# A change to a kernel

A Trainium2 kernel in Tile. Each change is traced through the code before it is run; then its result is given, and at the end why.

## The inputs

From the reference program:

~~~python
kernel_name = 'mk_conv_preact_d2_conv_nhwc64_970ad4'
~~~

The reference program's inputs, by name, type and shape:

~~~text
x: float32 [1, 512, 512, 64]
L0_conv_src_mask: int32 [1, 512]
L0_conv_norm_scale: float32 [64]
L0_conv_norm_bias: float32 [64]
L0_conv_Wl: float32 [64, 128]
L0_conv_bl: float32 [128]
L0_conv_Wr: float32 [64, 128]
L0_conv_br: float32 [128]
L0_conv_Wlg: float32 [64, 128]
L0_conv_blg: float32 [128]
L0_conv_Wrg: float32 [64, 128]
L0_conv_brg: float32 [128]
L0_conv_Wog: float32 [64, 128]
L0_conv_bog: float32 [128]
L0_conv_out_norm_scale: float32 [128]
L0_conv_out_norm_bias: float32 [128]
L0_conv_Wo: float32 [128, 64]
L0_conv_bo: float32 [64]
L1_conv_src_mask: int32 [1, 512]
L1_conv_norm_scale: float32 [64]
L1_conv_norm_bias: float32 [64]
L1_conv_Wl: float32 [64, 128]
L1_conv_bl: float32 [128]
L1_conv_Wr: float32 [64, 128]
L1_conv_br: float32 [128]
L1_conv_Wlg: float32 [64, 128]
L1_conv_blg: float32 [128]
L1_conv_Wrg: float32 [64, 128]
L1_conv_brg: float32 [128]
L1_conv_Wog: float32 [64, 128]
L1_conv_bog: float32 [128]
L1_conv_out_norm_scale: float32 [128]
L1_conv_out_norm_bias: float32 [128]
L1_conv_Wo: float32 [128, 64]
L1_conv_bo: float32 [64]
~~~

## The kernel

This version passes the check below. Parts that the changes do not touch are left out, as marked.

~~~python
from contextlib import ExitStack
import concourse.bass as bass
import concourse.tile as tile
from concourse import mybir
from concourse._compat import with_exitstack
from concourse.masks import make_identity
F32 = mybir.dt.float32
I32 = mybir.dt.int32
AF = mybir.ActivationFunctionType
ALU = mybir.AluOpType
AX = mybir.AxisListType
PSUM = bass.MemoryType.PSUM
DRAM = bass.MemoryType.DRAM
P = 128
# ... lines 15 to 28 stand in the diff
_NAMES = [
    "src_mask", "norm_scale", "norm_bias", "Wl", "bl", "Wr", "br", "Wlg", "blg", "Wrg", "brg",
    "Wog", "bog", "out_norm_scale", "out_norm_bias", "Wo", "bo",
]
def col(v: bass.AP) -> bass.AP:
    return v.rearrange("(p o) -> p o", o=1)
def row(v: bass.AP) -> bass.AP:
    return v.rearrange("(o n) -> o n", o=1)
def mid(v: bass.AP, n: int) -> bass.AP:
    p, c = v.shape
    return v.unsqueeze(1).broadcast_to([p, n, c])
# ... lines 40 to 57 stand in the diff
    tc: tile.TileContext,
    x: bass.AP,
    layers: list,
    out: bass.AP,
):
    nc = tc.nc
    _, L, _, D = x.shape
# ... lines 65 to 72 stand in the diff
    ps2 = ctx.enter_context(tc.tile_pool(name="ps2", bufs=2, space=PSUM))
    first = ctx.enter_context(ExitStack())
# ... lines 75 to 89 stand in the diff
    nc.vector.tensor_reduce(pair, same.rearrange("p (g t) -> p g t", t=2), AX.X, ALU.add)
    nc.vector.tensor_scalar(
        same.rearrange("p (g t) -> p g t", t=2), last(pair, 2), 1.0 / (2.0 * L * L), None, ALU.mult
    )
    def one_bank():
        return ps.tile([P, 512], F32, tag="ps", name="bank")
    def two_banks():
        return ps2.tile([P, 1024], F32, tag="ps2", name="banks")
    def rsqrt(o: bass.AP, v: bass.AP, vec=nc.vector, e=nc.vector):
# ... lines 99 to 110 left out
        e.tensor_scalar(t, t, 5.0, None, ALU.add)
        e.tensor_tensor(o, o, t, ALU.mult)
        e.tensor_tensor(t, o, o, ALU.mult)
        e.tensor_tensor(t, t, v, ALU.mult)
        e.tensor_scalar(t, t, -27.0 / 1024.0, 0.5625, ALU.mult, ALU.add)
# ... lines 116 to 122 stand in the diff
        r, at = {}, 0
        for nm, n in PARTS:
            r[nm] = pack[:, at : at + n]
            at += n
        return r
    def runs(n0: int, n1: int):
        n = n0
        while n < n1:
            r, k = divmod(n, NEAR)
            m = min(NEAR - k, n1 - n)
            yield n - n0, r, k, m
            n += m
    def strided(v: bass.AP, at: int, *dims) -> bass.AP:
        return bass.AP(tensor=v.tensor, offset=v.offset + at, ap=[list(d) for d in dims])
    def fetch_layer(i: int, w: dict, tmp) -> dict:
        def new(nm: str, shape: list, dt=F32):
            f[nm] = tmp.tile(shape, dt, name=f"{nm}_{i}")
            return f[nm]
        f = {}
        load = nc.scalar.dma_start
# ... lines 143 to 151 left out
        new("brow", [1, 5 * H])
        for n, nm in enumerate(("r", "rg", "l", "lg", "og")):
            load(f["brow"][:, n * H : (n + 1) * H], row(w[f"b{nm}"]))
        load(new("osc", [H, 1]), col(w["out_norm_scale"]))
        load(new("obr", [H, 1]), col(w["out_norm_bias"]))
# ... lines 157 to 167 stand in the diff
    def solve_layer(i: int, f: dict, r: dict, tmp, half: bass.AP):
        raw, brow = f["raw"], f["brow"]
        nc.vector.tensor_scalar(brow, brow, 1.0 / D, None, ALU.mult)
        hb = tmp.tile([P, P], F32, tag="hb", name=f"hb{i}")
# ... lines 172 to 174 left out
        for nm, lo, hi in (("right", 0, 2), ("left", 2, 4), ("gate", 4, 5)):
            lo, hi = lo * H, hi * H
# ... lines 177 to 194 left out
        nc.vector.tensor_tensor(r["ob"], f["obr"], inv, ALU.mult)
        nc.vector.tensor_scalar(r["Wo"], f["wo"], osc, None, ALU.mult)
        pb = one_bank()
        nc.tensor.matmul(pb[:, :D], lhsT=ones_row, rhs=f["bo"], start=True, stop=True)
        add = r["add"].rearrange("p (t c) -> p t c", c=D)
        nc.vector.tensor_copy(add[:, 0, :], pb[:, :D])
# ... lines 201 to 220 stand in the diff
        nc.vector.tensor_tensor(near, near, last(mq, NEAR), ALU.mult)
    def shifted(i: int, r: dict, tmp):
        add = r["add"].rearrange("p (t c) -> p t c", c=D)
        if i == 0:
            bias = tmp.tile([P, G], F32, name="bias")
# ... lines 226 to 229 left out
            spread(shift, bias)
        op = ALU.add if i else ALU.subtract
        nc.vector.tensor_tensor(add[:, 0, :], add[:, 0, :], shift, op)
        nc.vector.tensor_copy(add[:, 1, :], add[:, 0, :])
    def spread(o: bass.AP, v: bass.AP):
# ... lines 235 to 243 stand in the diff
        rsqrt(ga, ve)
        nc.vector.scalar_tensor_tensor(gb, mean, -1.0, ga, ALU.mult, ALU.mult)
    def input_stats(meanwhile):
        flat = x.rearrange("h w c -> (h w) c").rearrange("(p n) c -> p n c", p=P)
        per = L * L // P
        nt = min(128, per)
        n_t = per // nt
        with tc.tile_pool(name="gnx", bufs=3) as gx, tc.tile_pool(name="gns", bufs=1) as gs:
            st = gs.tile([P, G, n_t, 6], F32, name="gn_st")
# ... lines 253 to 291 left out
    class InOrder:
        def __init__(self, engine):
            self.engine = engine
# ... lines 295 to 297 left out
    class en:
        tensor, vector, scalar, gpsimd, sync = map(
            InOrder, (nc.tensor, nc.vector, nc.scalar, nc.gpsimd, nc.sync)
# ... lines 301 to 318 stand in the diff
                at, q0, q1 = r * (L + 1) + k - WIN, 0, P
                pieces = []
# ... lines 321 to 334 stand in the diff
                    if g0 < g1:
                        en.sync.dma_start(
                            z[q : q + 1, g0 * D : g1 * D],
                            strided(src, a * D, (D, 1), (1, (g1 - g0) * D)),
                        )
# ... lines 340 to 349 left out
    def transposed(u: Unit):
        if u.near is None and u.at > NU:
            u.pt = [two_banks().rearrange("c (n x) -> c n x", n=2)[:, :, : JU // 2 * S]]
            halves = [u.pt[0][:, n] for n in range(2)]
        else:
            halves = [one_bank()[:, : JU // 2 * S] for n in range(2)]
            u.pt = [h.unsqueeze(1) for h in halves]
# ... lines 357 to 468 stand in the diff
            en.vector.tensor_scalar(
                v[:, :ni].rearrange("p (k t) -> p k t", t=2), sti[:, : ni // 2, 2::3],
                1.0 / D, LN_EPS, ALU.mult, ALU.add,
            )
# ... lines 473 to 605 stand in the diff
            return [d[t] for d in (units, lefts) if t in d]
        loads, affines, inners = {}, {}, {}
        count = [1, 1, 2, 1, 2, 1, 1, 2, 1, 1, 1, 0, 1, 1, 0, 0]
        ahead = {}
        done = -4 - NU
# ... lines 611 to 614 left out
        for t in range(n_chunks * NU):
            for u in inputs(t):
                loads.setdefault(ahead[t] - 2, []).append(u)
                affines.setdefault(ahead[t], []).append(u)
                inners.setdefault(ahead[t] + 1, []).append((t, u))
        early = [u for t in sorted(loads) for u in loads[t] if u.near is None and u.at < 7]
# ... lines 621 to 627 stand in the diff
            for u in loads.get(t, []):
                if u not in early:
                    load(src, u)
# ... lines 631 to 648 stand in the diff
                affine(u, en.vector if u.at < NU + 4 else en.gpsimd)
            if t % 4 == 0 and t > NU:
                then_affine = affines.pop(t + 1, [])
            todo = []
            for at, u in inners.get(t, []):
                key = (at + 1) // 4
                if key not in sti:
                    sti[key] = sm.tile([P, 3 * NB // 4, 6], F32, tag="sti", name="sti", bufs=3), []
                st, us = sti[key]
                n = len(us) * (JU // 2)
# ... lines 659 to 684 stand in the diff
                inner_stats(*v)
            if t - 1 in outs:
                end(dst, outs[t - 1], w)
            if stats and t - 2 in outs:
                sums(outs[t - 2], t - 2 == first_t, t - 2 == last_t)
            if t % 4 == 0:
                st, us = sti.pop((t + 4) // 4, (None, []))
                so, os = sto or (None, [])
                sto = None
                for u in then_affine:
                    affine(u, en.gpsimd)
                then_affine = []
                if us or os:
                    solve(w, us, os, st, so)
# ... lines 699 to 705 stand in the diff
        def tile(self, shape: list, dtype, name: str, tag: str = None) -> bass.AP:
            n = shape[1] * (shape[2] if len(shape) > 2 else 1)
            v = self.t[:, self.at : self.at + n]
            self.at += n
            return v.rearrange("p (i c) -> p i c", i=shape[1]) if len(shape) > 2 else v
# ... lines 711 to 727 stand in the diff
        var = sm.tile([P, D], F32, tag="t_var", name="t_var")
        nc.vector.tensor_tensor(var, ev[:, :D], ev[:, :D], ALU.mult)
        nc.vector.tensor_tensor(var, ev[:, D:], var, ALU.subtract)
        nc.vector.tensor_scalar(var, var, 0.0, None, ALU.max)
        group_affine(ev[:, :D], var, sm)
# ... lines 733 to 743 stand in the diff
        def meanwhile(t: int):
            if t in (7, 11):
                i = int(t == 11)
# ... lines 747 to 774 stand in the diff
    wk = ctx.enter_context(tc.tile_pool(name="wk", bufs=3))
    onp = ctx.enter_context(tc.tile_pool(name="onp", bufs=1))
    gp = ctx.enter_context(tc.tile_pool(name="gp", bufs=1))
    next(one, None)
    nc.sync.dma_start(pack, spare)
    mid_stats(Slices(onp.tile([P, JU, H], F32, tag="on", name="on")))
# ... lines 781 to 805 left out
~~~

## The check

Each version is built for the chip and then run in the instruction-level simulator with its race detector on. The run must end, and the outputs must be finite and agree with the reference within bounds. A version can fail by a data race, a semaphore race, a deadlock, NaN or inf, wrong values, a read of memory that it has not written, or a refusal by the build. The simulator fills memory that was never written with NaN and refuses most reads of bytes that still belong to an earlier tile. Tile gives a tile its slot at its first write; tiles of one tag take their slots in the order in which the code first writes them, while other ready work may be reordered; a deadlock over slots is found when the kernel is built.

## Change 1, to the kernel above

~~~diff
--- before.py
+++ after.py
@@ -15,14 +15,18 @@
 WIN = 4
 NEAR = 2 * WIN + 1
 S = 64
+R4 = 4
 JC = 128
-JW = 16
+JW = 24
 JU = 8
-JQ = 4
 NU = JC // JU
+SUB = 4
+LATE = 4
+STEP = P - 2 * WIN
+AW = S + 3 * WIN
 HB = 8
-HA = 16
-NA = 3
+HA = 8
+NA = 4
 NB = 32
 GN_EPS = 1e-5
 LN_EPS = 1e-6
@@ -40,18 +44,46 @@
 def last(v: bass.AP, n: int) -> bass.AP:
     p, c = v.shape
     return v.unsqueeze(2).broadcast_to([p, c, n])
-class Block:
-    def __init__(self, s: int, lo: int, hi: int):
-        self.s, self.lo, self.hi, self.m = s, lo, hi, hi - lo
-def row_blocks(n: int) -> list:
-    step = S - 2 * WIN
-    starts = list(range(0, n - S, step)) + [n - S]
-    blocks, done = [], 0
-    for s in starts:
-        hi = S if s + S == n else S - WIN
-        blocks.append(Block(s, done - s, hi))
-        done = s + hi
-    return sorted(blocks, key=lambda b: b.m)
+class Chunk:
+    def __init__(self, c: int, n: int):
+        per = n // JC
+        whole = (n // STEP) * per
+        self.c, self.odd = c, c % 2
+        self.b, cc = divmod(c, per) if c < whole else (n // STEP, 0)
+        self.row = STEP * self.b
+        self.tail = c == whole
+        rows = n - self.row
+        self.place = (JC - JW) * self.odd
+        if self.tail:
+            self.groups = [(self.row, JC * q) for q in range(P // rows)]
+            spans = [(q * rows // R4, WIN // R4, rows // R4) for q in range(P // rows)]
+        else:
+            self.groups = [(self.row + 32 * r, JC * cc) for r in range(4)]
+            spans = [(0, WIN // R4 if self.b else 0, (P - WIN) // R4)]
+        self.rows = rows if self.tail else P
+        self.wide = R4 * sum(hi - lo for _, lo, hi in spans)
+        self.at = self.place + (JC - self.wide) * self.odd
+        subs = [(k + self.odd) % SUB for k in range(SUB)]
+        self.subs = subs
+        self.steps = [(s, g) for s in subs for g in range(4)]
+        if self.odd:
+            self.steps[-4:] = [(0, g) for g in (3, 2, 0, 1)]
+        self.units, col = [], self.at
+        for q, (base, lo, hi) in enumerate(spans):
+            i = lo
+            while i < hi:
+                ni = 1 if col % JU or i + 1 == hi else 2
+                self.units.append((col, ni, base + i, R4 * i, q if self.tail else cc))
+                col += ni * R4
+                i += ni
+        first = self.place + (JC - JW if not self.odd else 0)
+        def turn(u):
+            if self.tail:
+                return 0
+            if not self.odd:
+                return 0 if u[1] == 1 else 1 if u[0] >= first else 2
+            return 3 if JC <= u[0] < JC + JU else 0
+        self.units.sort(key=lambda u: (turn(u), u[0]))
 @with_exitstack
 def tile_two_banded_layers(
     ctx: ExitStack,
@@ -65,8 +97,8 @@
     H = layers[0]["Wl"].shape[1]
     x, out = x[0], out[0]
     G = D // 2
-    blocks = row_blocks(L)
-    LH = L // 2
+    chunks = [Chunk(c, L) for c in range(L // STEP * (L // JC) + 1)]
+    n_blocks = chunks[-1].b + 1
     const = ctx.enter_context(tc.tile_pool(name="const", bufs=1))
     sm = ctx.enter_context(tc.tile_pool(name="sm", bufs=2))
     dram = ctx.enter_context(tc.tile_pool(name="dram", bufs=1, space=DRAM))
@@ -75,15 +107,9 @@
     ps = first.enter_context(tc.tile_pool(name="ps", bufs=3, space=PSUM))
     psa = first.enter_context(tc.tile_pool(name="psa", bufs=1, space=PSUM))
     mid_x = dram.tile([L, L, D], F32, name="mid_x")
-    slab = S * (S + 2 * WIN) * HA
-    size = H // HA * slab
-    left_of = dram.tile([len(blocks), size], F32, name="left_of")
+    left_of = dram.tile([n_blocks, P, H * AW], F32, name="left_of")
     ident = const.tile([P, P], F32, name="ident")
     make_identity(nc, ident)
-    all_ones = const.tile([P, P], F32, name="all_ones")
-    nc.vector.memset(all_ones, 1.0)
-    ones_row = const.tile([1, P], F32, name="ones_row")
-    nc.vector.memset(ones_row, 1.0)
     same = const.tile([P, D], F32, name="same")
     nc.vector.tensor_tensor(same, ident[:, :D], ident[:, D:], ALU.add)
     pair = const.tile([P, G], F32, name="pair")
@@ -116,7 +142,7 @@
         e.tensor_tensor(o, o, t, ALU.mult)
     PARTS = (
         ("right", 2 * H), ("left", 2 * H), ("gate", H), ("Wo", D), ("ob", 1), ("add", 2 * D),
-        ("m", LH), ("m2", LH), ("near", NEAR * JQ),
+        ("m", L // JC), ("m2", L // JC), ("near", NEAR * R4),
     )
     n_pack = sum(n for _, n in PARTS)
     def views(pack: bass.AP) -> dict:
@@ -157,11 +183,11 @@
         load(new("wo", [H, D]), w["Wo"])
         load(new("bo", [1, D]), row(w["bo"]))
         load(new("mi", [1, L], I32), w["src_mask"])
-        load(new("mq", [P, JQ], I32), w["src_mask"][0].rearrange("(q r) -> q r", r=JQ))
-        nc.gpsimd.memset(new("ci", [P, JQ, NEAR], I32), 0)
-        load(f["ci"][1 : P - 1], strided(w["src_mask"], JQ - WIN, (JQ, P - 2), (1, JQ), (1, NEAR)))
+        load(new("mq", [P, R4], I32), w["src_mask"][0].rearrange("(q r) -> q r", r=R4))
+        nc.gpsimd.memset(new("ci", [P, R4, NEAR], I32), 0)
+        load(f["ci"][1 : P - 1], strided(w["src_mask"], R4 - WIN, (R4, P - 2), (1, R4), (1, NEAR)))
         m = w["src_mask"]
-        for r in range(JQ):
+        for r in range(R4):
             load(f["ci"][:1, r, WIN - r :], m[:, : NEAR - WIN + r])
             load(f["ci"][P - 1 :, r, : NEAR - 1 - r], m[:, L - NEAR + 1 + r :])
         return f
@@ -201,20 +227,21 @@
         mf = tmp.tile([1, L], F32, tag="mf", name=f"mf{i}")
         nc.vector.tensor_copy(mf, f["mi"])
         pm = one_bank()
-        nc.tensor.matmul(pm[:, :L], lhsT=ones_row, rhs=mf, start=True, stop=True)
-        for e in range(2):
-            part = slice(e * S, (e + 1) * S)
-            for o in range(2):
-                to = r["m"][part].rearrange("p (c n o k) -> p o c n k", n=JC // 4, o=2, k=2)[:, o]
-                of = pm[part, e * LH : (e + 1) * LH].rearrange(
-                    "p (c n k o) -> p o c n k", n=JC // 4, o=2, k=2
-                )[:, o]
-                q = JW // 4
-                nc.vector.tensor_copy(to[:, :, :q], of[:, :, JC // 4 - q :])
-                nc.vector.tensor_copy(to[:, :, q:], of[:, :, : JC // 4 - q])
+        mt = tmp.tile([1, L], F32, tag="mt", name=f"mt{i}")
+        nc.vector.tensor_copy(
+            mt.rearrange("o (n t k) -> o n t k", t=2, k=2),
+            mf.rearrange("o (n k t) -> o n t k", t=2, k=2),
+        )
+        for q in range(L // JC):
+            nc.tensor.matmul(
+                pm[:, q : q + 1], lhsT=mt[:, q * JC : (q + 1) * JC], rhs=ones_row[:, :1],
+                start=True, stop=True,
+            )
+        nc.vector.tensor_copy(r["m"], pm[:, : L // JC])
         nc.vector.tensor_tensor(r["m2"], r["m"], r["m"], ALU.mult)
+        nc.vector.tensor_scalar(r["m2"], r["m2"], 1.0 / H, None, ALU.mult)
         nc.vector.tensor_copy(r["near"].rearrange("p (r k) -> p r k", k=NEAR), f["ci"])
-        mq = tmp.tile([P, JQ], F32, tag="mqf", name=f"mqf{i}")
+        mq = tmp.tile([P, R4], F32, tag="mqf", name=f"mqf{i}")
         nc.vector.tensor_copy(mq, f["mq"])
         nc.vector.tensor_tensor(mq, mq, mq, ALU.mult)
         near = r["near"].rearrange("p (r k) -> p r k", k=NEAR)
@@ -235,9 +262,6 @@
         nc.vector.tensor_copy(o.rearrange("p (g t) -> p g t", t=2), last(v, 2))
     ga = const.tile([P, D], F32, name="ga")
     gb = const.tile([P, D], F32, name="gb")
-    shift = const.tile([P, D], F32, name="shift")
-    total = const.tile([P, G], F32, name="total")
-    fewer = const.tile([P, 2 * D], F32, name="fewer")
     def group_affine(mean: bass.AP, var: bass.AP, pool):
         ve = pool.tile([P, D], F32, name="g_ve")
         nc.vector.tensor_scalar(ve, var, GN_EPS, None, ALU.add)
@@ -301,18 +325,22 @@
         )
     zp = ctx.enter_context(tc.tile_pool(name="zp", bufs=12))
     class Unit:
-        def __init__(self, at: int, blk: Block = None, j: int = 0, near: int = None):
-            self.at, self.blk, self.j, self.near = at, blk, j, near
+        def __init__(self, at: int, group: tuple = None, s: int = 0, r: int = 0, near=None):
+            self.at, self.group, self.s, self.r, self.near = at, group, s, r, near
     def load(src: bass.AP, u: Unit):
         u.z = zp.tile([P, JU, D], F32, tag="z", name="z")
         if u.near is None:
-            rows = slice(u.blk.s, u.blk.s + S)
-            for e, j in enumerate((u.j, LH + u.j)):
-                en.sync.dma_start(u.z[e * S : (e + 1) * S], src[rows, j : j + JU, :])
+            i, j = u.group
+            en.sync.dma_start(
+                u.z.rearrange("p j c -> p (j c)"),
+                strided(
+                    src, (i * L + j + 32 * u.s) * D, (L * D, 32), (JU * D, 4), (1, JU * D)
+                ),
+            )
             return
         spans = [(0, u.near, u.near + JU)]
-        if u.near + JU > NEAR * JQ:
-            spans = [(o, u.near, u.near + JQ) for o in range(0, JU, JQ)]
+        if u.near + JU > NEAR * R4:
+            spans = [(o, u.near, u.near + R4) for o in range(0, JU, R4)]
         for o0, n0, n1 in spans:
             for o, r, k, m in runs(n0, n1):
                 z = u.z[:, o0 + o : o0 + o + m, :].rearrange("q m c -> q (m c)")
@@ -321,14 +349,14 @@
                 if r == 0 and k < WIN:
                     q0, g = 1, min(m, WIN - k)
                     pieces = [(0, 0, g, 0), (0, g, m, at + g)]
-                if r == JQ - 1 and k + m > WIN + 1:
+                if r == R4 - 1 and k + m > WIN + 1:
                     q1, g = P - 1, max(0, WIN + 1 - k)
-                    end = (P - 1) * JQ * (L + 1) + at
+                    end = (P - 1) * R4 * (L + 1) + at
                     pieces = [(P - 1, 0, g, end), (P - 1, g, m, L * L - m)]
                 en.sync.dma_start(
                     z[q0:q1],
                     strided(
-                        src, (q0 * JQ * (L + 1) + at) * D, (JQ * (L + 1) * D, q1 - q0), (1, m * D)
+                        src, (q0 * R4 * (L + 1) + at) * D, (R4 * (L + 1) * D, q1 - q0), (1, m * D)
                     ),
                 )
                 for q, g0, g1, a in pieces:
@@ -357,112 +385,152 @@
         for k in range(JU // 2):
             for n in range(2):
                 part = slice(n * S, (n + 1) * S)
+                o = halves[n][:, k * S : (k + 1) * S]
+                if u.near is None:
+                    o = halves[n].rearrange("c (i k g) -> c k i g", i=16, k=4)[:, k]
                 en.tensor.transpose(
-                    halves[n][:, k * S : (k + 1) * S],
-                    u.z[part, 2 * k : 2 * k + 2, :].rearrange("p j c -> p (j c)"),
+                    o, u.z[part, 2 * k : 2 * k + 2, :].rearrange("p j c -> p (j c)"),
                     ident[part, part],
                 )
     def kept(u: Unit):
-        u.t = ztp.tile([P, JU // 2, P], F32, tag="zT", name="zT")
-        to = u.t.rearrange("c k (n p) -> c n k p", n=2)
+        if u.near is None:
+            if u.r == 0:
+                zT[u.at // 4] = ztp.tile([P, 4, 512], F32, tag="zT", name="zT")
+            u.t = zT[u.at // 4][:, u.r]
+            to = u.t.rearrange("c (n x) -> c n x", n=2)
+        else:
+            u.t = ztg.tile([P, 512], F32, tag="zg", name="zn")
+            to = u.t.rearrange("c (k n p) -> c n k p", n=2, p=S)
         for n, pt in enumerate(u.pt):
-            en.scalar.activation(
-                to[:, n : n + pt.shape[1]], pt.rearrange("c n (k p) -> c n k p", p=S),
-                AF.Identity, bias=1.0,
-            )
+            v = pt if u.near is None else pt.rearrange("c n (k p) -> c n k p", p=S)
+            en.scalar.activation(to[:, n : n + pt.shape[1]], v, AF.Identity, bias=1.0)
         if u.near is None:
-            en.sync.dma_start(later[u.at], u.t)
-    def place(k: int, e: int) -> int:
-        return k // 2 * 4 + 2 * e + k % 2
-    def projected(u: Unit, q: int, w: bass.AP):
-        pr = two_banks().rearrange("p (e k h) -> p e k h", e=2, k=JQ // 2)
-        for k in range(JQ // 2):
+            en.sync.dma_start(later[u.at // NU][:, u.s, u.r * 512 : (u.r + 1) * 512], u.t)
+    def projected(of, q: int, w: bass.AP):
+        pr = two_banks().rearrange("p (e k h) -> p e k h", e=2, k=2)
+        for k in range(2):
             for e in range(2):
                 part = slice(e * D, (e + 1) * D)
                 en.tensor.matmul(
-                    pr[:, e, k, :], lhsT=u.t[part, q // 2 + k, :], rhs=w[part],
-                    start=True, stop=True,
+                    pr[:, e, k, :], lhsT=of(part, 2 * q + k), rhs=w[part], start=True, stop=True
                 )
         return pr
-    def right(u: Unit, q: int, w: dict):
-        pr = projected(u, q, w["right"]).rearrange("p e k h -> p (e k) h")
-        sg = wk.tile([P, JQ, H], F32, tag="sg", name="sg", bufs=2)
+    class Right:
+        def __init__(self, n: int, g: int, at: int):
+            self.n, self.g, self.at = n, g, at
+    def right(u: Right, q: int, w: dict):
+        t = zT[u.n].rearrange("c r (i k g) -> c k g (r i)", k=4, g=4)
+        pr = projected(lambda part, k: t[part, k, u.g], q, w["right"])
+        pr = pr.rearrange("p e k h -> p (e k) h")
+        sg = wk.tile([P, 4, H], F32, tag="sg", name="sg", bufs=2)
         en.scalar.activation(sg, pr[:, :, H:], AF.Sigmoid)
         en.vector.tensor_tensor(
-            RO[:, :, u.c + q : u.c + q + JQ, :],
+            RO[:, :, u.at + 4 * q : u.at + 4 * q + 4, :],
             pr[:, :, :H].rearrange("p j (h t) -> p h j t", t=2),
             sg.rearrange("p j (h t) -> p h j t", t=2), ALU.mult,
         )
     def left(u: Unit, q: int, w: dict):
-        n0 = u.near + q
-        pr = projected(u, q, w["left"])
-        sg = wk.tile([P, JQ, H], F32, tag="sg", name="sg", bufs=2)
-        sl = sg.rearrange("p j h -> p (j h)").rearrange("p (s j x) -> p s j x", j=JQ, x=HA)
-        sv = sl.rearrange("p s (k e) x -> p e k s x", e=2)
-        for e in range(2):
-            en.scalar.activation(
-                sv[:, e], pr[:, e, :, H:].rearrange("p k (s x) -> p k s x", x=HA), AF.Sigmoid
-            )
-        near = w["near"][:, n0 : n0 + JQ].unsqueeze(1).unsqueeze(3)
-        en.gpsimd.tensor_tensor(sl, sl, near.broadcast_to([P, H // HA, JQ, HA]), ALU.mult)
+        n0 = u.near + 4 * q
+        pr = projected(
+            lambda part, k: u.t[part].rearrange("c (k p) -> c k p", p=P)[:, k], q, w["left"]
+        )
+        sg = wk.tile([P, 4, H], F32, tag="sg", name="sg", bufs=2)
+        en.scalar.activation(sg, pr.rearrange("p e k h -> p (e k) h")[:, :, H:], AF.Sigmoid)
+        sg = sg.rearrange("p (e k) h -> p e k h", e=2)
+        near = w["near"][:, n0 : n0 + 4].rearrange("p (k e) -> p e k", e=2).unsqueeze(3)
+        en.gpsimd.tensor_tensor(sg, sg, near.broadcast_to([P, 2, 2, H]), ALU.mult)
+        side = RO[:, :, JC + 32 : JC + 32 + NEAR * R4 // 2 * 2, :].rearrange("p h j t -> p h (j t)")
+        side = side.rearrange("p h (t n) -> p h t n", t=2)
         for e in range(2):
             en.vector.tensor_tensor(
-                sv[:, e], pr[:, e, :, :H].rearrange("p k (s x) -> p k s x", x=HA), sv[:, e],
-                ALU.mult,
+                side[:, :, :, n0 + e : n0 + 4 : 2].rearrange("p h t k -> p k h t"),
+                pr[:, e, :, :H].rearrange("p k (h t) -> p k h t", t=2),
+                sg[:, e].rearrange("p k (h t) -> p k h t", t=2), ALU.mult,
             )
-        for o, r, k, m in runs(n0, n0 + JQ):
-            for n, b in enumerate(blocks):
-                q0 = b.s // JQ
-                at = n * size + (r * (S + 2 * WIN + 1) + k) * HA
-                en.sync.dma_start(
-                    strided(
-                        left_of, at, (JQ * (S + 2 * WIN + 1) * HA, S // JQ), (slab, H // HA),
-                        (1, m * HA),
-                    ),
-                    sl[q0 : q0 + S // JQ, :, o : o + m, :].rearrange("q s j x -> q s (j x)"),
-                )
-    def take_left(n: int, h: int) -> bass.AP:
-        A = lp.tile([P, S, HA], F32, tag="A", name="A")
-        at = n * size + h * slab + WIN * HA
+        for r in range(R4):
+            if not n0 < NEAR * (r + 1) <= n0 + 4:
+                continue
+            for q0, nq, row, a in spots:
+                for t in range(2):
+                    en.sync.dma_start(
+                        strided(
+                            left_of, ((row + r) * H + t) * AW + a + r,
+                            (R4 * H * AW + R4, nq), (2 * AW, H // 2), (1, NEAR),
+                        ),
+                        side[q0 : q0 + nq, :, t, NEAR * r : NEAR * (r + 1)],
+                    )
+    spots = []
+    for b in range(n_blocks - 1):
         for e in range(2):
-            en.sync.dma_start(
-                A[e * S : (e + 1) * S].rearrange("p i h -> p (i h)"),
-                strided(left_of, at, ((S + 2 * WIN) * HA, S), (1, S * HA)),
-            )
+            spots.append(((STEP * b + e * S) // R4, S // R4, b * P + e * S, WIN * e))
+    tail = chunks[-1]
+    for q in range(len(tail.groups)):
+        spots.append((
+            tail.row // R4, tail.rows // R4, tail.b * P + q * tail.rows,
+            q * tail.rows % S // tail.rows * (tail.rows + WIN),
+        ))
+    def take_left(c: int, h: int) -> bass.AP:
+        A = lp.tile([P, HA, AW], F32, tag="A", name="A")
+        en.sync.dma_start(
+            A.rearrange("p h a -> p (h a)"),
+            left_of[chunks[c].b][:, h * HA * AW : (h + 1) * HA * AW],
+        )
         return A
-    def mix(c: int, A: bass.AP, h0: int):
-        j0 = c % 2 * (JC - JW)
-        R = RO[:, :, j0 : j0 + JC, :]
-        pb = two_banks()
-        ph = pb.rearrange("i (h j) -> i h j", j=JC)
-        for turn in range(2):
-            for h in range(HB // 2):
+    def mix(c: Chunk, A: bass.AP, h0: int):
+        W = c.wide
+        m1 = W // 2 if c.tail else S
+        m0 = W // 2 if c.tail else W - S + 2 * WIN
+        v = m0 + m1 - W
+        n = HB if HB * m0 <= 512 else HB // 2
+        for h1 in range(h0, h0 + HB, n):
+            pb = two_banks()
+            ph = [
+                pb[:, e * 512 : e * 512 + n * m].rearrange("j (h w) -> j h w", w=m)
+                for e, m in enumerate((m0, m1))
+            ]
+            for h in range(n):
                 for e in range(2):
-                    part = slice(e * S, (e + 1) * S)
-                    hh = (turn ^ e) * (HB // 2) + h
+                    part, o = slice(e * S, (e + 1) * S), ph[e][:, h]
+                    a = A[part, h1 % HA + h]
+                    if c.tail:
+                        rhs = a[:, : 2 * (c.rows + WIN)].rearrange("p (q x) -> p q x", q=2)
+                        rhs = rhs[:, :, 2 * WIN : c.rows + WIN]
+                        o = o.rearrange("j (q x) -> j q x", q=2)
+                    else:
+                        rhs = a[:, WIN : WIN + m1] if e else a[:, S + 2 * WIN - m0 : S + 2 * WIN]
                     en.tensor.matmul(
-                        ph[part, hh, :], lhsT=A[part, :, h0 % HA + hh],
-                        rhs=R[part, (h0 + hh) // 2, :, hh % 2],
+                        o, lhsT=RO[part, (h1 + h) // 2, c.place : c.place + JC, h % 2], rhs=rhs,
                         start=True, stop=True,
                     )
-        q = HB // 4
-        for n in range(2):
-            o = R[:, h0 // 2 + n * q : h0 // 2 + (n + 1) * q]
-            v = pb.rearrange("i (h t j) -> i h j t", t=2, j=JC)[:, n * q : (n + 1) * q]
-            if n == 0:
-                en.scalar.copy(o, v)
-            else:
-                en.vector.tensor_copy(o, v)
+            o = RO[:, h1 // 2 : (h1 + n) // 2, c.at : c.at + W, :]
+            x, y = (p.rearrange("j (h t) w -> j h w t", t=2) for p in ph)
+            en.scalar.copy(o[:, :, : m0 - v], x[:, :, : m0 - v])
+            en.vector.tensor_copy(o[:, :, m0:], y[:, :, v:])
+            if v:
+                en.vector.tensor_tensor(
+                    o[:, :, m0 - v : m0], x[:, :, m0 - v :], y[:, :, :v], ALU.add
+                )
     class Out:
-        def __init__(self, blk: Block, u: Unit, m: int):
-            self.blk, self.at, self.j, self.c, self.m = blk, u.at, u.j, u.c, m
+        def __init__(self, c: Chunk, unit: tuple):
+            self.chunk = c
+            self.c, self.ni, self.i4, i, self.m = unit
+            row, self.j = c.groups[self.m] if c.tail else c.groups[0]
+            self.row, self.n_looks = row + i, 2 * self.ni
+            self.k = c.units.index(unit)
+            self.last = self.k == len(c.units) - 1
     def out_stats(o: Out, st: bass.AP, k: int):
         en.vector.bn_stats(
             st[:, k, :],
             RO[:, :, o.c + 2 * k : o.c + 2 * k + 2, :].rearrange("p h j t -> p h t j"),
         )
     def solve(w: dict, ins: list, outs: list, sti, sto):
-        ni, no = len(ins) * JU, len(outs) * JU
+        ni, no = len(ins) * JU, R4 * sum(o.ni for o in outs)
+        spans = []
+        for o in outs:
+            n = R4 * o.ni
+            if spans and spans[-1][0] == o.m:
+                n += spans.pop()[1]
+            spans.append((o.m, n))
         v = sm.tile([P, 3 * NB], F32, tag="var", name="var", bufs=1)[:, : ni + no]
         r = sm.tile([P, 3 * NB], F32, tag="rs", name="rs", bufs=3)[:, : ni + no]
         if ni:
@@ -473,133 +541,154 @@
             for n, u in enumerate(ins):
                 u.rs = r[:, n * JU : (n + 1) * JU]
         if no:
-            js = slice(outs[0].m, outs[0].m + no)
-            vo = v[:, ni:]
-            en.vector.scalar_tensor_tensor(
-                vo.rearrange("p (k t) -> p k t", t=2), sto[:, :, 2::3], 1.0 / H,
-                w["m2"][:, js].rearrange("p (k t) -> p k t", t=2), ALU.mult, ALU.mult,
-            )
-            en.vector.tensor_scalar(vo, vo, LN_EPS, None, ALU.add)
-            nm = sm.tile([P, NB], F32, tag="nm", name="nm")[:, :no]
+            at = 0
+            for m, n in spans:
+                en.vector.tensor_scalar(
+                    v[:, ni + at : ni + at + n].rearrange("p (k t) -> p k t", t=2),
+                    sto[:, at // 2 : (at + n) // 2, 2::3],
+                    w["m2"][:, m : m + 1], LN_EPS, ALU.mult, ALU.add,
+                )
+                at += n
+            nm = sm.tile([P, NB + R4], F32, tag="nm", name="nm")[:, :no]
             en.vector.tensor_scalar(
-                nm.rearrange("p (k t) -> p k t", t=2), sto[:, :, 1::3], -1.0, None, ALU.mult
+                nm.rearrange("p (k t) -> p k t", t=2), sto[:, : no // 2, 1::3], -1.0, None,
+                ALU.mult,
             )
         rsqrt(r, v, en.vector, en.gpsimd)
         if no:
             ro = r[:, ni:]
-            en.gpsimd.tensor_tensor(ro, ro, w["m"][:, js], ALU.mult)
+            at = 0
+            for m, n in spans:
+                en.gpsimd.tensor_scalar(
+                    ro[:, at : at + n], ro[:, at : at + n], w["m"][:, m : m + 1], None, ALU.mult
+                )
+                at += n
             en.gpsimd.tensor_tensor(nm, nm, ro, ALU.mult)
-            for n, o in enumerate(outs):
-                o.rs, o.nm = ro[:, n * JU : (n + 1) * JU], nm[:, n * JU : (n + 1) * JU]
+            at = 0
+            for o in outs:
+                n = R4 * o.ni
+                o.rs, o.nm = ro[:, at : at + n], nm[:, at : at + n]
+                at += n
     def norm(o: Out):
         o.on = onp.tile([P, JU, H], F32, tag="on", name="on")
-        for j in range(JU):
+        for j in range(R4 * o.ni):
             en.scalar.activation(
                 o.on[:, j, :].rearrange("p (h t) -> p h t", t=2), RO[:, :, o.c + j, :],
                 AF.Identity, bias=o.nm[:, j : j + 1], scale=o.rs[:, j : j + 1],
             )
     def recall(o: Out):
-        o.t = ztg.tile([P, JU // 2, P], F32, tag="zg", name="zg")
-        en.sync.dma_start(o.t, later[o.at])
+        t = ztg.tile([P, 512], F32, tag="zg", name="zg")
+        o.t = t[:, : 256 * o.ni].rearrange("c (s x) -> c s x", s=SUB)
+        en.sync.dma_start(o.t, later[o.chunk.c][:, :, o.i4 * S : (o.i4 + o.ni) * S])
     def gates(o: Out, w: dict):
-        b = o.blk
-        n = 2 * JQ * b.m
-        pgs = [one_bank()[:, :n].rearrange("h (k p) -> h k p", p=b.m) for e in range(2)]
-        for e, pg in enumerate(pgs):
-            part = slice(e * D, (e + 1) * D)
-            en.tensor.matmul(
-                pg, lhsT=w["gate"][part],
-                rhs=o.t[part].rearrange("c k (e p) -> c (k e) p", e=2)[:, :, b.lo : b.hi],
-                start=True, stop=True,
-            )
-        g = gp.tile([H, 4 * JQ * (S - WIN)], F32, tag="gate", name="gate")
+        n = 256 * o.ni
+        pgs = [one_bank()[:, :n] for e in range(2)]
+        for k in range(4):
+            for e, pg in enumerate(pgs):
+                part = slice(e * D, (e + 1) * D)
+                en.tensor.matmul(
+                    pg.rearrange("h (k y s g) -> h k s y g", k=4, s=SUB, g=4)[:, k],
+                    lhsT=w["gate"][part],
+                    rhs=o.t[part].rearrange("c s (y k g) -> c k s y g", k=4, g=4)[:, k],
+                    start=True, stop=True,
+                )
+        g = gp.tile([H, 1024], F32, tag="gate", name="gate")
+        o.g = g[:, : 2 * n]
+        to = o.g.rearrange("h (q e k x) -> h e q k x", q=2, e=2, k=2)
         for e, pg in enumerate(pgs):
             en.scalar.activation(
-                g[:, e * n : (e + 1) * n].rearrange("h (k p) -> h k p", p=b.m), pg, AF.Sigmoid
+                to[:, e], pg.rearrange("h (q k x) -> h q k x", q=2, k=2), AF.Sigmoid
             )
-        o.g = g[:, : 2 * n].rearrange("h (x n p) -> h n x p", n=2, p=b.m)
-    def turned(o: Out, w: dict):
-        b = o.blk
-        pts = [one_bank().rearrange("h (x p) -> h x p", p=S) for n in range(2)]
-        for e in range(2):
-            for k in range(JQ):
-                for n, pt in enumerate(pts):
-                    part = slice(n * S, (n + 1) * S)
-                    en.tensor.transpose(
-                        pt[:, e * JQ + k, :], o.on[part, place(k, e), :], ident[part, part]
-                    )
+    def turned(o: Out, w: dict, acc_to):
+        ni = o.ni
+        pts = [one_bank()[:, : 256 * ni] for n in range(2)]
+        for i in range(R4 * ni):
+            for n, pt in enumerate(pts):
+                part = slice(n * S, (n + 1) * S)
+                v = pt.rearrange("h (r y s) -> h y s r", r=JU, s=JU)
+                en.tensor.transpose(v[:, i], o.on[part, i, :], ident[part, part])
+        z = ZH[o.n % len(ZH)][:, : 512 * ni].rearrange("h (x n s) -> h n x s", n=2, s=JU)
+        g = o.g.rearrange("h (x n s) -> h n x s", n=2, s=JU)
         for n, pt in enumerate(pts):
+            more = {"accum_out": acc_to(n)} if acc_to else {}
             en.vector.scalar_tensor_tensor(
-                ZH[(2 * o.n + n) % len(ZH)][:, :, : b.m], pt[:, :, b.lo : b.hi], w["ob"],
-                o.g[:, n], ALU.add, ALU.mult,
+                z[:, n], pt.rearrange("h (x s) -> h x s", s=JU), w["ob"], g[:, n],
+                ALU.add, ALU.mult, **more,
             )
-    def rows_of(v: bass.AP, o: Out, e: int):
-        b, j = o.blk, e * LH + o.j
-        return v[b.s + b.lo : b.s + b.hi, j : j + JU, :].rearrange("p (k t) c -> p k (t c)", t=2)
+    def rows_of(v: bass.AP, o: Out):
+        return strided(
+            v, (o.row * L + o.j) * D, (L * D, R4 * o.ni), (JU * D, JC // JU), (1, JU * D)
+        )
     def fetch(src: bass.AP, o: Out, w: dict, n: int):
         o.n, o.xr = n, XR[n % len(XR)]
-        for e in range(2):
-            en.sync.dma_start(o.xr[e * S : e * S + o.blk.m, :, 1 : 1 + 2 * D], rows_of(src, o, e))
-    def biased(o: Out, w: dict, stats: bool):
-        n = S + o.blk.m
-        f = o.xr[:n, :, 1 : 1 + 2 * D]
-        add = fewer if stats and o.blk.m < S - WIN else w["add"]
-        en.gpsimd.tensor_tensor(f, f, mid(add[:n], JU // 2), ALU.add)
+        en.sync.dma_start(o.xr[: o.ni * S], rows_of(src, o))
+    def biased(o: Out, w: dict):
+        f = o.xr[: o.ni * S].rearrange("p (j c) -> p j c", c=2 * D)
+        en.gpsimd.tensor_tensor(f, f, mid(w["add"][: o.ni * S], JU // 2), ALU.add)
     def end(dst: bass.AP, o: Out, w: dict):
-        m = o.blk.m
-        po = one_bank().rearrange("i (j c) -> i j c", c=D)
-        for k in range(JQ):
-            for e in range(2):
-                for n in range(2):
-                    en.tensor.matmul(
-                        po[n * S : (n + 1) * S, 2 * k + e, :],
-                        lhsT=ZH[(2 * o.n + n) % len(ZH)][:, e * JQ + k, :], rhs=w["Wo"],
-                        start=True, stop=True,
-                    )
-        f = o.xr[: S + m, :, 1 : 1 + 2 * D]
-        en.vector.tensor_tensor(
-            f, po[: S + m].rearrange("i (k t) c -> i k (t c)", t=2), f, ALU.add
-        )
-        for e in range(2):
-            en.sync.dma_start(rows_of(dst, o, e), o.xr[e * S : e * S + m, :, 1 : 1 + 2 * D])
+        ni = o.ni
+        po = one_bank()
+        z = ZH[o.n % len(ZH)][:, : 512 * ni].rearrange(
+            "h (q t k i x) -> h q k t i x", q=2, t=2, k=2, i=ni
+        )
+        for r in range(JU):
+            q, k, t = r // 4, r // 2 % 2, r % 2
+            for i in range(ni):
+                en.tensor.matmul(
+                    po[i * S : (i + 1) * S, r * D : (r + 1) * D], lhsT=z[:, q, k, t, i],
+                    rhs=w["Wo"], start=True, stop=True,
+                )
+        f = o.xr[: ni * S]
+        en.vector.tensor_tensor(f, po[: ni * S], f, ALU.add)
+        en.sync.dma_start(rows_of(dst, o), f)
     def sums(o: Out, first: bool, final: bool):
-        n = S + o.blk.m
-        for k in range(JU // 2):
-            for t in range(2):
-                en.tensor.matmul(
-                    acc[t * D : (t + 1) * D], lhsT=o.xr[:n, k, 1 + t * D : 1 + (t + 1) * D],
-                    rhs=o.xr[:n, k, t * (D + 1) : (t + 1) * (D + 1)],
-                    start=first and k == 0, stop=final and k == JU // 2 - 1,
+        n = o.ni * S
+        for r in range(JU):
+            v, t = o.xr[:n, r * D : (r + 1) * D], r % 2
+            en.tensor.matmul(
+                acc[t * D : (t + 1) * D], lhsT=v, rhs=v,
+                start=first and r < 2, stop=final and r >= JU - 2,
+            )
+    def layer(src: bass.AP, dst: bass.AP, w: dict, stats: bool, then=None):
+        n_chunks = len(chunks)
+        units, rights, outs, lefts, mixes, looks, slabs = {}, {}, {}, {}, {}, {}, {}
+        free = NA * [NU]
+        slots = [(10, 6), (11, 6), (12, 6)], [(13, 3), (14, 3), (15, 3), (16, 7)]
+        slots += tuple([(n + k, 4) for k in range(4)] for n in (17, 21))
+        for ch in chunks:
+            c = ch.c
+            t0 = (c + 1) * NU + LATE
+            for k in range(NU):
+                r = k % 4
+                units[c * NU + k] = Unit(c * NU + k, group=ch.groups[r], s=ch.subs[k // 4], r=r)
+                s, g = ch.steps[k]
+                rights[c * NU + LATE + k] = Right(
+                    c * SUB + ch.subs.index(s), g, ch.place + s * 32 + g * JU
                 )
-    def layer(src: bass.AP, dst: bass.AP, w: dict, stats: bool, then=None):
-        per = LH // JC
-        n_chunks = len(blocks) * per
-        LAG = NU + 14
-        own = NU - JW // JU
-        units, outs, lefts, mixes, looks, slabs = {}, {}, {}, {}, {}, {}
-        free = NA * [NU - 2]
-        look = [n for n, k in zip(range(10, 25), (5, 5, 6, 3, 3, 3, 7) + 8 * (4,)) for _ in range(k)]
-        for c in range(n_chunks):
-            b, t0 = blocks[c // per], (c + 1) * NU
-            for k in range(NU):
-                t = c * NU + k
-                units[t] = u = Unit(t, blk=b, j=c % per * JC + k * JU)
-                j = k * JU if c % 2 == 0 else (JC + k * JU if k < own else JC - JW + (k - own) * JU)
-                u.c = j
-            for f in range(NU):
-                o = outs[c * NU + LAG + f] = Out(
-                    b, units[c * NU + (f + own) % NU], c % per * JC + f * JU
-                )
-                for k in range(JU // 2):
-                    looks.setdefault(t0 + look[f * (JU // 2) + k], []).append((o, k))
+            ahead_one = len(ch.units) == NU and not ch.tail
+            k = t0 + 14 - ahead_one
+            own = [Out(ch, u) for u in ch.units]
+            for f, o in enumerate(own):
+                outs[k + f] = o
+            f = 0
+            for n, spots_of in enumerate(slots):
+                m = 4 + (ahead_one and n == 0)
+                todo = [(o, k) for o in own[f : f + m] for k in range(o.n_looks)]
+                f += m
+                size = 5 if n == 0 and not ahead_one else None
+                for at, cap in spots_of:
+                    cap = cap if size is None or at == spots_of[-1][0] else size
+                    looks.setdefault(t0 + at, []).extend(todo[:cap])
+                    todo = todo[cap:]
+                assert not todo
             step = [t0 + n for n, k in enumerate((2, 1, 2, 2, 1, 2, 1, 2, 2, 1)) for _ in range(k)]
             for n, t in enumerate(step):
                 mixes.setdefault(t, []).append((c, n * HB))
             for h in range(H // HA):
                 slabs.setdefault(free[-NA], []).append((c, h))
                 free.append(step[(h + 1) * (HA // HB) - 1] + 1)
-        for n in range(0, NEAR * JQ, JU):
-            t = 3 + n // JU * 2
+        for n in range(0, NEAR * R4, JU):
+            t = 1 + n // JU * 2
             lefts[t] = Unit(t, near=n)
         first_t, last_t = min(outs), max(outs)
         def inputs(t: int) -> list:
@@ -621,7 +710,7 @@
         for u in early:
             load(src, u)
         yield
-        A, sti, sto, then_affine = {}, {}, None, []
+        A, sti, sto, then_affine, tot = {}, {}, None, [], None
         for t in range(min(loads), last_t + 3):
             if then and t == max(units) + 2:
                 then()
@@ -631,18 +720,18 @@
             if t + 1 in outs:
                 fetch(src, outs[t + 1], w, t + 1)
             for c, h in slabs.get(t, []):
-                A[c, h] = take_left(c // per, h)
+                A[c, h] = take_left(c, h)
             if t + 2 in outs:
                 recall(outs[t + 2])
             looking = []
             for o, k in looks.get(t, []):
                 if sto is None:
-                    sto = sm.tile([P, NB // 2, 6], F32, tag="sto", name="sto"), []
+                    sto = sm.tile([P, NB // 2 + 2, 6], F32, tag="sto", name="sto"), []
                 st, os = sto
                 if k == 0:
                     os.append(o)
-                n = (len(os) - 1) * (JU // 2)
-                looking.append((o, st[:, n : n + JU // 2, :], k))
+                n = sum(p.n_looks for p in os[:-1])
+                looking.append((o, st[:, n : n + o.n_looks, :], k))
             for v in looking[:3]:
                 out_stats(*v)
             for u in affines.pop(t, []):
@@ -659,26 +748,35 @@
                 u.mean = st[:, n : n + JU // 2, 1::3]
                 todo += [(u, st[:, n : n + JU // 2, :], k) for k in range(JU // 2)]
                 us.append(u)
-            if t in units:
-                right(units[t], 0, w)
+            if t in rights:
+                right(rights[t], 0, w)
             for v in looking[3:5]:
                 out_stats(*v)
             if t in outs:
                 gates(outs[t], w)
-            if t in units:
-                right(units[t], JQ, w)
+            if t in rights:
+                right(rights[t], 1, w)
             if t in lefts:
-                for q in range(0, min(JU, NEAR * JQ - lefts[t].near), JQ):
+                for q in range(min(JU, NEAR * R4 - lefts[t].near) // 4):
                     left(lefts[t], q, w)
             for u in inputs(t + 2):
                 inner_norm(u)
             if t in outs:
-                turned(outs[t], w)
+                o = outs[t]
+                if stats and (tot is None or o.chunk is not tot[0]):
+                    tot = o.chunk, sm.tile([H, 2 * NU], F32, tag="tot", name="tot")
+                    en.vector.memset(tot[1], 0.0)
+                i = 2 * o.k
+                turned(o, w, (lambda n: tot[1][:, i + n : i + n + 1]) if stats else None)
+                if stats and o.last:
+                    en.vector.tensor_reduce(
+                        whole[:, o.chunk.c : o.chunk.c + 1], tot[1], AX.X, ALU.add
+                    )
             for u in inputs(t + 1):
                 transposed(u)
                 kept(u)
             if t in outs:
-                biased(outs[t], w, stats)
+                biased(outs[t], w)
             for v in looking[5:]:
                 out_stats(*v)
             for v in todo:
@@ -699,7 +797,7 @@
             if t + 1 in outs:
                 norm(outs[t + 1])
             for n, (c, h0) in enumerate(mixes.get(t, [])):
-                mix(c, A[c, h0 // HA], h0)
+                mix(chunks[c], A[c, h0 // HA], h0)
     class Slices:
         def __init__(self, t: bass.AP):
             self.t, self.at = t.rearrange("p j h -> p (j h)"), 0
@@ -711,17 +809,24 @@
     def mid_stats(sm):
         sums = sm.tile([P, 2], F32, tag="t_sums", name="t_sums")
         sq = sm.tile([P, D], F32, tag="t_sq", name="t_sq")
-        for t, at in enumerate((0, D)):
-            part, c = slice(t * D, (t + 1) * D), slice(1 - t, 1 - t + D)
-            nc.vector.tensor_copy(sums[part, 0:1], acc[part, at : at + 1])
-            nc.vector.tensor_tensor(sq[part], acc[part, c], ident[part, part], ALU.mult)
+        every = sm.tile([H, 1], F32, tag="t_all", name="t_all")
+        nc.vector.tensor_reduce(every, whole, AX.X, ALU.add)
+        ps_sum = one_bank()
+        nc.tensor.matmul(ps_sum[:D, :1], lhsT=w["Wo"], rhs=every, start=True, stop=True)
+        nc.vector.memset(sums, 0.0)
+        nc.vector.tensor_copy(sums[:D, 0:1], ps_sum[:D, :1])
+        for t in range(2):
+            part = slice(t * D, (t + 1) * D)
+            nc.vector.tensor_tensor(sq[part], acc[part], ident[part, part], ALU.mult)
         nc.vector.tensor_reduce(sums[:, 1:2], sq, AX.X, ALU.add)
         rhs = sm.tile([P, 2, D], F32, tag="t_rhs", name="t_rhs")
         for i in range(2):
             nc.vector.tensor_scalar(rhs[:, i, :], same, sums[:, i : i + 1], None, ALU.mult)
+        ones = sm.tile([P, P], F32, tag="t_ones", name="t_ones")
+        nc.vector.memset(ones, 1.0)
         pm = one_bank()[:, : 2 * D]
         nc.tensor.matmul(
-            pm, lhsT=all_ones, rhs=rhs.rearrange("p i c -> p (i c)"), start=True, stop=True
+            pm, lhsT=ones, rhs=rhs.rearrange("p i c -> p (i c)"), start=True, stop=True
         )
         ev = sm.tile([P, 2 * D], F32, tag="t_ev", name="t_ev")
         nc.vector.tensor_copy(ev, pm)
@@ -733,11 +838,17 @@
     two = layer(mid_x, out, w, False)
     one = layer(x, mid_x, w, True, lambda: next(two))
     with tc.tile_pool(name="setup", bufs=1) as tmp:
+        all_ones = tmp.tile([P, P], F32, name="all_ones")
+        nc.vector.memset(all_ones, 1.0)
+        ones_row = tmp.tile([1, P], F32, name="ones_row")
+        nc.vector.memset(ones_row, 1.0)
+        shift = tmp.tile([P, D], F32, name="shift")
+        total = tmp.tile([P, G], F32, name="total")
         half = tmp.tile([P, P], F32, name="half")
         nc.vector.memset(half, 0.0)
         for e in range(2):
             nc.vector.memset(half[e * D : (e + 1) * D, e * D : (e + 1) * D], 1.0 / D)
-        nothing = tmp.tile([P, S * (S + 2 * WIN) // 2], F32, name="nothing")
+        nothing = tmp.tile([P, H * AW // 2], F32, name="nothing")
         nc.gpsimd.memset(nothing, 0.0)
         got = [fetch_layer(i, v, tmp) for i, v in enumerate(layers)]
         later_pack = tmp.tile([P, n_pack], F32, name="later_pack")
@@ -747,28 +858,22 @@
                 solve_layer(i, got[i], (w, views(later_pack))[i], tmp, half)
         input_stats(meanwhile)
         next(one)
-        z = left_of.rearrange("b (p n) -> (b p) n", n=S * (S + 2 * WIN) // 2)
-        for n in range(0, z.shape[0], P):
-            en.sync.dma_start(z[n : n + P], nothing[: min(P, z.shape[0] - n)])
+        for b in range(n_blocks):
+            for i in range(2):
+                en.sync.dma_start(
+                    left_of[b][:, i * H * AW // 2 : (i + 1) * H * AW // 2], nothing
+                )
         for i, r in enumerate((w, views(later_pack))):
             shifted(i, r, tmp)
         nc.scalar.dma_start(spare, later_pack)
-        nc.vector.tensor_copy(fewer, w["add"])
-        for to, m in ((fewer, S - 2 * WIN), (w["add"], S - WIN)):
-            for e in range(2):
-                nc.scalar.dma_start(to[e * S + m : (e + 1) * S], nothing[: S - m, : 2 * D])
     keep = ctx.enter_context(tc.tile_pool(name="keep", bufs=1))
     RO = keep.tile([P, H // 2, 2 * JC - JW, 2], F32, name="RO")
-    XR = [keep.tile([P, JU // 2, 2 * D + 2], F32, name=f"XR{i}") for i in range(4)]
-    for t in XR:
-        nc.vector.memset(t, 0.0)
-        for at in (0, 2 * D + 1):
-            nc.vector.memset(t[:, :, at : at + 1], 1.0)
-    ZH = [keep.tile([H, 2 * JQ, S], F32, name=f"ZH{i}") for i in range(4)]
-    for t in ZH:
-        nc.gpsimd.memset(t, 0.0)
-    acc = psa.tile([P, 512], F32, name="acc")[:, : D + 1]
-    later = dram.tile([len(blocks) * LH // JU, P, JU // 2, P], F32, name="later")
+    XR = [keep.tile([P, JU * D], F32, name=f"XR{i}") for i in range(4)]
+    ZH = [keep.tile([H, 1024], F32, name=f"ZH{i}") for i in range(2)]
+    whole = keep.tile([H, len(chunks)], F32, name="whole")
+    acc = psa.tile([P, 512], F32, name="acc")[:, :D]
+    zT = {}
+    later = dram.tile([len(chunks), P, SUB, 2048], F32, name="later")
     ztp = ctx.enter_context(tc.tile_pool(name="ztp", bufs=2))
     ztg = ctx.enter_context(tc.tile_pool(name="ztg", bufs=2))
     lp = ctx.enter_context(tc.tile_pool(name="lp", bufs=NA))
~~~

### Trace

**Step 1. The diff, hunk by hunk.**
- Constants: `R4`, `JW=24`, `SUB`, `LATE`, `STEP=120`, `AW=76`, `HA=8`, `NA=4`.
- `Chunk` replaces `Block`: row blocks of 128, columns, units, place in `RO`.
- `left_of` becomes `[n_blocks, P, H*AW]`; the ones tiles leave `const`.
- `m`, `m2` become per-partition columns made by matmul; `near` uses `R4`.
- `shift`, `total`, `fewer` leave `const`.
- `Unit`, `load`, `transposed`, `kept`, `projected`, `right`, `left`: new `zT` tiles `[P,4,512]`, left values staged in `RO`, band written to `left_of`.
- `take_left`, `mix`: output partitions become j; two PSUM banks per mix; three evacuations, one adding both banks.
- `Out`, `solve`, `norm`, `recall`, `gates`, `turned`, `end`, `sums`: new shapes, `accum_out` into `tot`, `whole`.
- `layer`: new schedules for rights, looks, lefts.
- `mid_stats`: the sum comes from `whole` through `w["Wo"]`.
- Setup and `keep` tiles: zero fill of `left_of`, `XR`, `ZH`, `later`.

**Step 2. Shapes.** `"(q r) -> q r", r=R4` into `[P, R4]` gives L = 512. D = 64 follows from `ident[:, :D] + ident[:, D:]`; `pr` of 2·2·2H = 1024 columns gives H = 128. There are 4·4+1 = 17 chunks and 5 blocks; the tail starts at row 480 with 32 rows. `wide` is 124 for b=0, 120 for b=1..3, and 4·4·7 = 112 for the tail. Odd chunks have `place` 104 and `at` 108 or 112, ending at 232 = 2·128−24. The `RO` indices fit.

**Step 3. Units and looks.** Does `assert not todo` hold? At b=0 even, columns 0..120 give 15 pairs and one single; the single sorts first, so the first five units have 18 looks against caps 6+6+6. At b=0 odd, `at`=108 gives a single first, again 18. For b>0 there are 15 pairs; four units make 16 = 5+5+6. Next: 16 = 3+3+3+7, then 4·4. In the tail each q gives three pairs and a single, 16 units, 14 looks per four. At most four units reach one solve group: `sto` has 18 look rows and `nm` 36 columns, enough for 18 looks. The assertion holds.

**Step 4. The left band.** `left` at n0 = 0, 4, …, 32 writes `side` columns n0..n0+3. The test `n0 < NEAR*(r+1) <= n0+4` fires at n0 = 8, 16, 24, 32 for r = 0..3, after all nine columns of that r were written. `side` is `RO` columns 160..195. Could a right overwrite them? Chunk 1's first right is at t = 8·2+4 = 20 since NU = 16, while lefts sit at t = 1..9; Tile also tracks the overlap.
The band address puts row i of half e at position i+k+4e, maximum 63+8+4 = 75 < 76. For the tail, q odd starts at 36, maximum 36+31+8 = 75. Zeros come from `nothing`: H·AW/2 = 4864 columns, two per block, covering 9728. Those bytes are written before `left` by the DRAM tile's dependencies.

**Step 5. `mix` geometry.** At b=0: m0 = 124−64+8 = 68, m1 = 64, v = 8. `e=0` reads positions 4..71, output rows 0..67; `e=1` reads positions 4..67, output rows 60..123. Rows 60..67 need contributions from both halves. At b=1..3, m0 = 64, output rows 4..67 and 60..123, again v = 8. In the tail m0 = m1 = 56, v = 0. Banks: 8·68 = 544 > 512 makes n = 4; otherwise 8·64 = 512 fits exactly. The halves e use different row groups and different banks, so the rule about row tiles in one bank is kept.

**Step 6. The evacuation.** `pb = two_banks()` is a tile of `ps2`, whose space is PSUM. `ph` are slices of `pb`, and `x, y` are views of `ph`. The line is
`en.vector.tensor_tensor(o[:, :, m0 - v : m0], x[:, :, m0 - v :], y[:, :, :v], ALU.add)`.
Are both inputs in PSUM? Yes: no copy stands between. The Trainium skill's PSUM page says a VectorE instruction may take at most one tensor input from PSUM, and that with two trn2 reads the second as zeros and reports no error. So in 16 of 17 chunks the eight columns for rows 60..67 lose the second half's part: row 64, for instance, loses contraction rows 64..68 of 60..68. The values stay finite. Whether the builder refuses such an instruction is not stated, and the simulator's modelling of it is not shown.

**Step 7. `mid_stats`.** The outer code runs `next(one, None)`, then `nc.sync.dma_start(pack, spare)`, then `mid_stats(...)`. `views(pack)` makes slices of `pack`; the setup loop pairs `w` with layer 0 and `views(later_pack)` with layer 1, and `spare` receives `later_pack`. Both layers are given the same `w`, so `w` lies over `pack`, though its defining line is left out. The new line `nc.tensor.matmul(ps_sum[:D, :1], lhsT=w["Wo"], rhs=every, ...)` is issued after that DMA. Tile orders the matmul after the write, so it is no race: it reads layer 1's `Wo`. `every` is the pixel sum of layer 0's gated values, which `end` projected with layer 0's `Wo`. The first moment for the mid group norm is thus formed with the wrong matrix. The old code took sums from `acc` and had no such read. How large the error is depends on the data; it is finite.

**Step 8. `turned`, `sums`.** `scalar_tensor_tensor` has one PSUM tensor, `pt`; `g` is SBUF. `tot` is `[H, 32]`, zeroed, index 2k+n ≤ 31; unused columns stay 0. Every chunk has its last unit, so `whole[:, c]` is written for all 17. `acc` opens each half with r = 0, 1: separate quadrants, so neither `start` clears the other. Closed.

**Step 9. PSUM of the mask.** Four one-column matmuls with `start=True` share a bank; none accumulates, clearing leaves data, and only columns 0..3 are read. Closed.

**Step 10. Space.** Printed persistent tiles: `RO` 118784, `zp` 24576, `ztp` 16384, `lp` 9728, `XR` 8192, `ZH` 8192, `ztg` 4096, `onp` 4096, `gp` 4096, `sg` 4096 sum to 202240 bytes. `const` and `pack` add about 4.9 KB and the printed tiles of `sm` about 4.7 KB, near 211.9 KB against about 208 KiB. Tiles in left-out lines decide the rest, so this total cannot be completed.

**Step 11. Weighing.** Two places give finite wrong numbers: the two-PSUM-input add, on every schedule, and the layer-1 `Wo` in the mid statistics, also on every schedule. A refusal of the add or of the space would come first but is unsupported by a printed line. The forecast is wrong values, with a refusal by the build second.

Verdict before the run: it gives wrong values (chance of passing: 22 in 100).

### Result

The version was refused by the build.

~~~text
AssertionError: tensor_tensor: in0 and in1 cannot both be in PSUM; an instruction reads at most one non-scalar input from PSUM (copy one to SBUF first)
  line 883, in tile_two_banded_layers: next(one, None)
  line 800, in layer: mix(chunks[c], A[c, h0 // HA], h0)
  line 510, in mix: en.vector.tensor_tensor(
  line 321, in <lambda>: return lambda *a, **k: tc.keep_in_program_order(f(*a, **k))
~~~

## Trying a fix

Step 6 found this: at line 510 of `mix`, `in0` and `in1` are `x` and `y`, both PSUM views. One operand must come from SBUF; `o` can hold `y`. Step 7's finding, likely since `w`'s definition is left out, needs `pack` reloaded after `mid_stats`.

~~~diff
--- before.py
+++ after.py
@@ -506,8 +506,8 @@
             x, y = (p.rearrange("j (h t) w -> j h w t", t=2) for p in ph)
             en.scalar.copy(o[:, :, : m0 - v], x[:, :, : m0 - v])
-            en.vector.tensor_copy(o[:, :, m0:], y[:, :, v:])
+            en.vector.tensor_copy(o[:, :, m0 - v :], y)
             if v:
                 en.vector.tensor_tensor(
-                    o[:, :, m0 - v : m0], x[:, :, m0 - v :], y[:, :, :v], ALU.add
+                    o[:, :, m0 - v : m0], x[:, :, m0 - v :], o[:, :, m0 - v : m0], ALU.add
                 )
     class Out:
@@ -882,6 +882,6 @@
     gp = ctx.enter_context(tc.tile_pool(name="gp", bufs=1))
     next(one, None)
+    mid_stats(Slices(onp.tile([P, JU, H], F32, tag="on", name="on")))
     nc.sync.dma_start(pack, spare)
-    mid_stats(Slices(onp.tile([P, JU, H], F32, tag="on", name="on")))
     first.close()
     ps = ctx.enter_context(tc.tile_pool(name="ps_all", bufs=4, space=PSUM))
~~~

`y` has m1 = W - m0 + v columns, so it fills `o` from m0 - v to W exactly; the add then reads one PSUM and one SBUF operand, in place, ordered by Tile. The moved load lets `mid_stats` read layer 0's `Wo`. No tile is added. The refusal came before any gate or output was traced, so a fault there or the near-full SBUF total of step 10 may still show. Chance of passing: 77 in 100.

The patched version passed the check.

The run confirms that the add passes the check with `y` first copied into `RO`, and the SBUF space sufficed; the patched version was not run on a chip. It cures the fault: the add keeps its place and sum, and now reads one input from PSUM and one from SBUF. "needs `pack` reloaded after `mid_stats`" is unproven: it guesses at the left-out definition of `w`, and no run tested the move alone.

## Why change 1 failed

A VectorE instruction may take at most one tensor input from PSUM. The Trainium skill's PSUM page gives this limit, and the builder enforces it. Before the change each half of `mix` filled its own partitions of one PSUM tile, and copies with a single input evacuated it. In every chunk but the tail, the change made the halves share eight output columns, each half with its part in its own bank, so the parts had to be added.

On a chip. The build refuses this version, so no program exists and nothing reaches a chip.

The trace in hindsight. Step 6 found the instruction and traced both inputs to PSUM, then treated the build's refusal as unstated. Step 11 called a refusal "unsupported by a printed line" and chose wrong values. The check lists a refusal by the build among the ways to fail, and the PSUM page gives the one-input limit. The run shows that the builder enforces it, and a refusal comes before any values.

Steps 7 and 11 held the read of `w["Wo"]` in `mid_stats`, after `nc.sync.dma_start(pack, spare)`, to give wrong values on every schedule. The patched version moves that load in the same patch as the add, so its pass does not show that the old order fails the check. Whether the read took layer 1's `Wo` stays open, because the line that defines `w` is not printed.

Step 3 says at most four units reach one solve group. In the first group of each chunk of the first row block, `m` is 5: four pairs and a single, which make the 18 looks and 36 columns it cites.

To carry over. When a VectorE instruction has two tensor inputs, as in the `tensor_tensor` here, trace both to their pools. If both are in PSUM, forecast a refusal by the build, not wrong values.
